# A change to a kernel

A Trainium2 kernel in raw Bass. Each change is traced through the code before it is run; then its result is given, and at the end why.

## The inputs

The reference program's inputs, by name, type and shape:

~~~text
L0_attn_a_x: float32 [1, 2048, 128]
L0_attn_a_Wq: float32 [128, 128]
L0_attn_a_Wk: float32 [128, 128]
L0_attn_a_Wv: float32 [128, 128]
L0_attn_a_Wo: float32 [128, 128]
L0_attn_b_qkv_w: float32 [128, 384]
L0_attn_b_qkv_b: float32 [384]
L0_attn_b_out_w: float32 [128, 128]
L0_attn_b_out_b: float32 [128]
L0_ffn_ln1_g: float32 [128]
L0_ffn_ln1_b: float32 [128]
L0_ffn_Wqkv: float32 [128, 384]
L0_ffn_bqkv: float32 [384]
L0_ffn_Wo: float32 [128, 128]
L0_ffn_bo: float32 [128]
L0_ffn_ln2_g: float32 [128]
L0_ffn_ln2_b: float32 [128]
L0_ffn_gate_w: float32 [128, 8]
L0_ffn_W1: float32 [8, 128, 512]
L0_ffn_b1: float32 [8, 512]
L0_ffn_W2: float32 [8, 512, 128]
L0_ffn_b2: float32 [8, 128]
L0_ffn_rW1: float32 [128, 512]
L0_ffn_rb1: float32 [512]
L0_ffn_rW2: float32 [512, 128]
L0_ffn_rb2: float32 [128]
L0_ffn_coef_w: float32 [128, 2]
L0_ffn_coef_b: float32 [2]
~~~

## The kernel

This version passes the check below. Parts that the changes do not touch are left out, as marked.

~~~python
from contextlib import ExitStack
import concourse.bass as bass
from concourse import mybir
from concourse.alu_op_type import AluOpType as ALU
F32, BF16 = mybir.dt.float32, mybir.dt.bfloat16
ACT = mybir.ActivationFunctionType
AX = mybir.AxisListType
P = 128
T, D, H, DH = 2048, 128, 16, 8
TILES = T // P
CHUNK = 512
CT = CHUNK // P
CHUNKS = T // CHUNK
QUAD = 4
QUADS = H // QUAD
PAIRS = H // 2
SLOT = 64
MCOL = 48
FFN, EXPERTS = 512, 8
NE = EXPERTS + 1
FC = FFN // P
SCALE = DH ** -0.5
MASKED = -1e30
UNIT = 1024
LEAD = 21
NQ = 4
Q_PARTS = (0, 0, 1, 1, 0, 2)
K_PARTS = (0, 1, 0, 1, 2, 0)
# ... lines 29 to 44 left out
    first = [next(i for i, u in enumerate(units) if u[0] == b) for b in range(NQ)]
# ... lines 46 to 66 left out
        sched.append(e)
    return keys, start, steps, len(units), sched[:LEAD + early], sched[LEAD + early:]
def build(nc, x, a_wq, a_wk, a_wv, a_wo, l_wqkv, l_bqkv, l_wo, l_bo, ln1_g, ln1_b, f_wqkv, f_bqkv,
          f_wo, f_bo, ln2_g, ln2_b, gate_w, w1, b1, w2, b2, rw1, rb1, rw2, rb2, coef_w, coef_b, out):
    top = ExitStack()
    def sb(name, cols, dt=F32, parts=P):
        return top.enter_context(nc.sbuf_tensor(name, [parts, cols], dt))
    def sem(name):
        return top.enter_context(nc.semaphore(name))
    made = {}
    def phase_sems(phase, names):
        if phase in made:
            with nc.Block() as block:
                @block.sync
                def _(sp):
                    for h in made[phase].values():
                        sp.sem_clear(h)
        else:
            made[phase] = {n: sem(f"{phase}_{n}") for n in names}
        return made[phase]
    X = sb("X", T)
    U = sb("U", T)
    XH = sb("XH", T)
    QT = sb("QT", TILES * H * SLOT, BF16)
    KT = sb("KT", PAIRS * T, BF16)
    V = sb("V", T)
    AR = sb("AR", 19456)
    W2S = sb("W2S", NE * FC * D)
    IDF = sb("IDF", P)
    IDB = sb("IDB", P, BF16)
    MQK = sb("MQK", P, BF16)
    MKQ = sb("MKQ", P, BF16)
    UPTO = sb("UPTO", P)
    ONES = sb("ONES", P)
    MHALF = sb("MHALF", TILES)
    AW = sb("AW", 4 * D)
    LW = sb("LW", 4 * D)
    FW = sb("FW", 4 * D)
    LB = sb("LB", 4 * D)
    FB = sb("FB", 4 * D)
    GB = sb("GB", 4)
    GC = sb("GC", EXPERTS + 2)
    GCB = sb("GCB", EXPERTS + 2)
    RANK = sb("RANK", EXPERTS)
    B1T = sb("B1T", NE * FC)
    B2S = sb("B2S", D, F32, NE)
    ST6 = sb("ST6", CT * 6)
    MV = sb("MV", CT * 2)
    VE = sb("VE", CT)
    RSTD = sb("RSTD", CT)
    MX = sb("MX", NQ * CT * QUAD * 2)
    NM = sb("NM", 2 * CT * QUAD)
    RC = sb("RC", CT * QUAD)
    PS = top.enter_context(nc.psum_tensor("PS", [P, 8 * 512], F32))
    def bank(i, n=1):
        return PS[:, 512 * i:512 * (i + n)]
    def arena(at, cols, dt=F32):
        words = cols if dt == F32 else cols // 2
        v = AR[:, at:at + words]
        return v if dt == F32 else v.bitcast(dt)
    s_in, s_cst, s_wt, s_wtc = sem("inputs_loaded"), sem("constants_made"), sem("a_weights_turned"), sem("a_weights_kept")
    RAW = arena(0, 4 * D)
    B1R = arena(512, P)
    with nc.Block() as block:
        @block.sync
        def _(sp):
            n = 0
# ... lines 134 to 147 left out
            for dst, src in loads:
                sp.dma_start(dst, src).then_inc(s_in, 16)
                n += 16
            sp.wait_ge(s_in, n)
        n_loads = 1 + 4 + 4 + 4 + 4 + 3 + 2 + 2 + NE
        @block.gpsimd
        def _(pool):
            pool.memset(IDF[:, :], 0.0).then_inc(s_cst, 1)
            pool.memset(ONES[:, :], 1.0).then_inc(s_cst, 1)
            pool.memset(MQK[:, :], 0.0).then_inc(s_cst, 1)
            pool.memset(MKQ[:, :], 0.0).then_inc(s_cst, 1)
            pool.memset(MHALF[:, :], -0.5).then_inc(s_cst, 1)
            pool.memset(GCB[:, 0:EXPERTS], 0.0).then_inc(s_cst, 1)
            for e in range(EXPERTS):
                pool.memset(RANK[:, e:e + 1], float(EXPERTS - e)).then_inc(s_cst, 1)
            pool.wait_ge(s_cst, 6 + EXPERTS)
            pool.affine_select(out=IDF[:, :], in_=IDF[:, :], compare_op=ALU.not_equal, fill=1.0, base=0,
                               pattern=[[-1, P]], channel_multiplier=1).then_inc(s_cst, 1)
            pool.affine_select(out=MQK[:, :], in_=MQK[:, :], compare_op=ALU.is_ge, fill=MASKED, base=0,
                               pattern=[[-1, P]], channel_multiplier=1).then_inc(s_cst, 1)
            pool.affine_select(out=MKQ[:, :], in_=MKQ[:, :], compare_op=ALU.is_ge, fill=MASKED, base=0,
                               pattern=[[1, P]], channel_multiplier=-1).then_inc(s_cst, 1)
            pool.affine_select(out=UPTO[:, :], in_=ONES[:, :], compare_op=ALU.is_ge, fill=0.0, base=0,
                               pattern=[[1, P]], channel_multiplier=-1).then_inc(s_cst, 1)
            pool.wait_ge(s_cst, 10 + EXPERTS)
            pool.tensor_copy(IDB[:, :], IDF[:, :]).then_inc(s_cst, 1)
        @block.tensor
        def _(pe):
            pe.wait_ge(s_cst, 10 + EXPERTS)
            pe.wait_ge(s_in, 16 * n_loads)
            for i in range(4):
                pe.transpose(bank(0)[:, D * i:D * i + D], RAW[:, D * i:D * i + D], IDF[:, :])
            n = NE * FC
            pe.transpose(bank(1)[:, 0:n], B1R[0:n, :], IDF[0:n, 0:n]).then_inc(s_wt, 1)
        @block.scalar
        def _(act):
            act.wait_ge(s_wt, 1)
            act.copy(AW[:, :], bank(0)).then_inc(s_wtc, 1)
            act.copy(B1T[:, :], bank(1)[:, 0:NE * FC]).then_inc(s_wtc, 1)
        @block.vector
        def _(dve):
            dve.memset(QT[:, :].bitcast(F32), 0.0).then_inc(s_wtc, 1)
    def norm_dve(dve, s, c, j, n, src, dst):
        k = n * c + j
        if k:
            dve.wait_ge(s["xh"], CT * k)
        for i in range(CT):
            dve.bn_stats(ST6[:, 6 * i:6 * i + 6], src[:, bass.ds((CT * c + i) * P, P)]).then_inc(s["st"], 1)
        dve.wait_ge(s["st"], CT * k + CT)
        for i in range(CT):
            dve.bn_aggr(MV[:, 2 * i:2 * i + 2], ST6[:, 6 * i:6 * i + 6]).then_inc(s["mv"], 1)
        dve.wait_ge(s["mv"], CT * k + CT)
        dve.wait_ge(s["rstd"], k + 1)
        for i in range(CT):
            dve.tensor_scalar(dst[:, bass.ds((CT * c + i) * P, P)], src[:, bass.ds((CT * c + i) * P, P)],
                              MV[:, 2 * i:2 * i + 1], RSTD[:, i:i + 1], ALU.subtract, ALU.mult).then_inc(s["xh"], 1)
    def norm_pool(pool, s, k):
        pool.wait_ge(s["mv"], CT * k + CT)
        if k:
            pool.wait_ge(s["xh"], CT * k)
        pool.tensor_scalar(VE[:, :], MV[:, :].rearrange("p (t two) -> p t two", two=2)[:, :, 1], 1e-5, None,
                           ALU.add).then_inc(s["ve"], 1)
        pool.wait_ge(s["ve"], k + 1)
        pool.tensor_tensor(RSTD[:, :], VE[:, :], MHALF[:, 0:CT], ALU.pow).then_inc(s["rstd"], 1)
    def prepare(kind):
        s = phase_sems("prepare", ("st", "mv", "ve", "rstd", "xh", "turned", "xt", "qkv", "qk", "v",
                                            "a0", "r1", "a1", "a2", "tok", "ktp", "kte", "e", "ones", "bias"))
        W = {"a": AW, "f": FW, "l": LW}[kind]
        B = {"a": None, "f": FB, "l": LB}[kind]
        norms = 2 if kind == "f" else 1
        KTOK = [arena(4096 * p // 2 * 1, 4096, BF16) for p in range(2)]
        QK = [arena(4096 + 1024 * p, 1024) for p in range(2)]
        R1 = [arena(6144 + 1024 * p, 1024) for p in range(2)]
        A = [[arena(8192 + 512 * (3 * p + i), 1024, BF16) for i in range(3)] for p in range(2)]
        XT = [arena(11264 + 512 * p, 512) for p in range(2)]
        TB = [bank(0), bank(1)]
        G = [bank(2, 3), bank(5, 3)]
        QF = KT[:, :].bitcast(F32)
# ... lines 226 to 393 left out
    def attention(causal):
# ... lines 395 to 398 left out
        PR = [arena(2048 * i, 2048) for i in range(2)]
        QM = [arena(4096 + 512 * b, 1024, BF16) for b in range(NQ)]
        QA = [arena(6144 + 1024 * b, QUAD * CHUNK, BF16) for b in range(NQ)]
        QB = [arena(10240 + 1024 * i, QUAD * CHUNK, BF16) for i in range(2)]
        CTX = arena(12288, 512)
        CN = arena(12800, 512)
        KC = arena(13312, 2 * T, BF16)
        KN = arena(15360, 2 * T, BF16)
        VC = arena(17408, TILES * QUAD * 32)
        parts = [-(-(CT * (b + 1) * P if causal else T) // UNIT) for b in range(NQ)]
        MB = [bank(0, 2), bank(2, 2)]
        SB = [bank(4), bank(5)]
        ACC, MISC = bank(6), bank(7)
# ... lines 412 to 414 left out
        before = {k: sum(j[0] == k for e in lead_in for j in e["jobs"]) for k in ("qa", "qb", "ctx")}
        EV = {"qa": "qae", "qb": "qbe", "ctx": "ctxe"}
# ... lines 417 to 497 left out
        seen_lead, _ = seen_before(lead_in, zero, zero)
        per = {"qa": NQ, "qb": NQ, "ctx": NQ}
        seen_body, seen_end = seen_before(body, before, per)
        def in_quad(e, last):
            keep = lambda x: not (last and x[0])
            return [u for u in e["units"] if keep(u)], [j for j in e["jobs"] if not (last and j[1])]
        def pe_products(pe, g, list_):
            for u, i in list_:
                pe_unit(pe, g, *u, in_next=u[0] == 1, only=i)
# ... lines 507 to 620 left out
        for st, e in enumerate(body):
# ... lines 622 to 650 left out
            pool.tensor_tensor(dst, cn, rc, ALU.mult).then_inc(s["done"], 1)
        with nc.Block() as block:
            @block.sync
            def _(sp):
                sp.dma_start(kv(KN), kv(KT[:, :])[:, 2:4, :]).then_inc(s["kn"], 16)
                with sp.Fori(0, QUADS - 2) as g:
                    sp.wait_ge(s["kc"], g + 2)
                    sp.wait_ge(s["score"], per_quad * (g + 1) + lead_units)
                    sp.dma_start(kv(KN), kv(KT[:, :])[:, bass.ds(2 * g + 4, 2), :]).then_inc(s["kn"], 16)
            @block.gpsimd
            def _(pool):
                pool.sem_inc(s["done"], 1)
                for b in range(NQ):
                    pool_stage(pool, 0, b)
                with pool.Fori(0, QUADS - 1) as g:
                    for b in range(NQ):
                        pool_stage(pool, g + 1, b)
                        pool_context(pool, g, b)
                for b in range(NQ):
                    pool_context(pool, QUADS - 1, b)
# ... lines 671 to 690 left out
            def _(act):
                for name in ("exp", "acc", "ctxe"):
                    act.sem_inc(s[name], 1)
                for e in lead_in:
                    for job in e["jobs"]:
                        act_job(act, 0, *job)
                with act.Fori(0, QUADS - 1) as g:
                    act_body(act, g, False)
                act_body(act, QUADS - 1, True)
            @block.tensor
            def _(pe):
                for name in ("pv", "ctx"):
                    pe.sem_inc(s[name], 1)
                pe.wait_ge(s["kc"], 1)
                pe.wait_ge(s["qset"], NQ + 2)
                for st, e in enumerate(lead_in):
                    for k, job in enumerate(e["jobs"]):
                        pe_job(pe, 0, *job, seen_lead[st][k])
                    for u in e["units"]:
                        pe_unit(pe, 0, *u, in_next=False)
                pe.wait_ge(s["vset"], 2)
                with pe.Fori(0, QUADS - 1) as g:
                    pe_body(pe, g, False)
                pe_body(pe, QUADS - 1, True)
    def project_out(W, dst_of, res):
        s = phase_sems("project", ("t", "te", "o", "oe"))
        CTT = [arena(512 * p, 512) for p in range(2)]
        with nc.Block() as block:
            @block.tensor
            def _(pe):
                def turn(c):
                    if c >= 2:
                        pe.wait_ge(s["te"], c - 1)
                    for i in range(CT):
                        ins = pe.transpose(bank(c % 2)[:, P * i:P * i + P], XH[:, (CT * c + i) * P:(CT * c + i + 1) * P], IDF[:, :])
                    ins.then_inc(s["t"], 1)
                turn(0)
                for c in range(CHUNKS):
                    if c + 1 < CHUNKS:
                        turn(c + 1)
                    pe.wait_ge(s["te"], c + 1)
                    if c >= 2:
                        pe.wait_ge(s["oe"], c - 1)
                    for i in range(CT):
                        ins = pe.matmul(bank(2 + c % 2)[:, P * i:P * i + P], CTT[c % 2][:, P * i:P * i + P], W, start=True, stop=True)
                    ins.then_inc(s["o"], 1)
            @block.scalar
            def _(act):
                for c in range(CHUNKS):
                    act.wait_ge(s["t"], c + 1)
                    if c >= 2:
                        act.wait_ge(s["o"], c - 1)
                    act.copy(CTT[c % 2], bank(c % 2)).then_inc(s["te"], 1)
            @block.vector
            def _(dve):
                for c in range(CHUNKS):
                    dve.wait_ge(s["o"], c + 1)
                    a = slice(CHUNK * c, CHUNK * c + CHUNK)
                    dve.tensor_tensor(dst_of[:, a], bank(2 + c % 2), res[:, a], ALU.add).then_inc(s["oe"], 1)
    def experts():
        s = phase_sems("experts", ("w", "st", "mv", "ve", "rstd", "xh", "t", "xt", "lg", "r", "ex", "sw",
                                            "stt", "sts", "b2", "h", "gelu", "y", "acc", "xx"))
        W1S = QT[:, :].bitcast(F32)
        W1R = arena(0, FFN)
        XTT = KT[:, :].bitcast(F32)[:, 0:T]
        HT = [KT[:, :].bitcast(F32)[:, T + 2048 * i:T + 2048 * (i + 1)] for i in range(2)]
        L = arena(512, TILES * 10)
        EX = arena(768, TILES * 10)
        G1 = arena(1024, TILES * 8)
        R = arena(1280, 16 * TILES)
        SW = arena(2048, TILES * NE)
        SWT = arena(2304, T)
        def w1(e, f):
            if e == EXPERTS:
                return W1R[:, P * f:P * f + P]
            return W1S[:, FFN * e + P * f:FFN * e + P * f + P]
        def v3(a, n):
            return a.rearrange("p (t n) -> p t n", n=n)
        def col(a):
            return a.unsqueeze(2)
        with nc.Block() as block:
            @block.sync
            def _(sp):
                sp.dma_start(W1S.rearrange("p (e f) -> p e f", f=FFN)[:, 0:EXPERTS, :], w1_in.rearrange("e p f -> p e f")).then_inc(s["w"], 16)
                sp.dma_start(W1R, rw1).then_inc(s["w"], 16)
            @block.gpsimd
            def _(pool):
                for c in range(CHUNKS):
                    norm_pool(pool, s, c)
                pool.tensor_tensor(X[:, :], X[:, :], U[:, :], ALU.add).then_inc(s["xx"], 1)
            @block.vector
            def _(dve):
                for c in range(CHUNKS):
                    norm_dve(dve, s, c, 0, 1, U, XH)
                n = [0]
                def then(ins):
                    n[0] += 1
                    ins.then_inc(s["r"], 1)
                    dve.wait_ge(s["r"], n[0])
                r = lambda i: R[:, 16 * i:16 * i + 16]
                dve.wait_ge(s["lg"], TILES)
                then(dve.tensor_tensor(v3(L, 10), v3(bank(4)[:, 0:160], 10), GCB[:, :].unsqueeze(1).to_broadcast([P, TILES, 10]), ALU.add))
                dve.tensor_reduce(r(0), v3(L, 10)[:, :, 0:8], AX.X, ALU.max)
# ... lines 794 to 797 left out
                then(dve.tensor_tensor(v3(G1, 8), v3(G1, 8), RANK[:, :].unsqueeze(1).to_broadcast([P, TILES, 8]), ALU.mult))
                then(dve.tensor_reduce(r(2), v3(G1, 8), AX.X, ALU.max))
                then(dve.tensor_tensor(v3(G1, 8), v3(G1, 8), col(r(2)).to_broadcast([P, TILES, 8]), ALU.is_equal))
                dve.wait_ge(s["ex"], 1)
                dve.tensor_reduce(r(3), v3(EX, 10)[:, :, 0:8], AX.X, ALU.add)
                then(dve.tensor_reduce(r(4), v3(EX, 10)[:, :, 8:10], AX.X, ALU.add))
                dve.reciprocal(r(5), r(3))
                then(dve.reciprocal(r(6), r(4)))
                then(dve.tensor_tensor(r(7), r(5), r(6), ALU.mult))
                then(dve.tensor_tensor(r(8), r(7), v3(EX, 10)[:, :, 8], ALU.mult))
                dve.tensor_tensor(v3(SW, NE)[:, :, 0:8], v3(G1, 8), col(r(8)).to_broadcast([P, TILES, 8]), ALU.mult)
                dve.tensor_tensor(v3(SW, NE)[:, :, 8], r(6), v3(EX, 10)[:, :, 9], ALU.mult).then_inc(s["sw"], 1)
                dve.wait_ge(s["sw"], 1)
                dve.wait_ge(s["xx"], 1)
                for c in range(CHUNKS):
                    dve.wait_ge(s["b2"], c + 1)
                    a = slice(CHUNK * c, CHUNK * c + CHUNK)
                    dve.tensor_tensor(X[:, a], X[:, a], bank(6 + c % 2), ALU.add).then_inc(s["acc"], 1)
                with dve.Fori(0, CHUNKS) as c:
                    for e in range(NE):
                        k = NE * c + e
                        dve.wait_ge(s["y"], 1 + k + 1)
                        dve.wait_ge(s["acc"], CHUNKS + k)
                        for i in range(CT):
                            a = bass.ds((CT * c + i) * P, P)
                            ins = dve.scalar_tensor_tensor(out=X[:, a], in0=bank(6 + e % 2)[:, P * i:P * i + P],
                                                           scalar=SW[:, bass.ds((CT * c + i) * NE + e, 1)], in1=X[:, a],
                                                           op0=ALU.mult, op1=ALU.add)
                        ins.then_inc(s["acc"], 1)
            @block.scalar
            def _(act):
                act.sem_inc(s["gelu"], 1)
                for c in range(CHUNKS):
                    act.wait_ge(s["t"], c + 1)
                    act.activation(XTT[:, CHUNK * c:CHUNK * c + CHUNK], bank(c % 2), ACT.Identity, bias=GB[:, 3:4],
                                   scale=GB[:, 2:3]).then_inc(s["xt"], 1)
                act.wait_ge(s["r"], 3)
                act.activation(EX, EX, ACT.Exp).then_inc(s["ex"], 1)
                for c in range(CHUNKS):
                    act.wait_ge(s["stt"], c + 1)
                    act.copy(SWT[0:NE, CHUNK * c:CHUNK * c + CHUNK], bank(2 + c % 2)[0:NE, :]).then_inc(s["sts"], 1)
                with act.Fori(0, CHUNKS) as c:
                    for e in range(NE):
                        k = NE * c + e
                        act.wait_ge(s["y"], 1 + NE * c + max(e - 1, 0))
                        for f in range(FC):
                            act.wait_ge(s["h"], FC * k + f + 1)
                            act.activation(HT[e % 2][:, CHUNK * f:CHUNK * f + CHUNK], bank(2 + f), ACT.Gelu,
                                           bias=B1T[:, FC * e + f:FC * e + f + 1]).then_inc(s["gelu"], 1)
            @block.tensor
            def _(pe):
                pe.sem_inc(s["y"], 1)
                for c in range(CHUNKS):
                    pe.wait_ge(s["xh"], CT * (c + 1))
                    if c >= 2:
                        pe.wait_ge(s["xt"], c - 1)
                    for i in range(CT):
                        ins = pe.transpose(bank(c % 2)[:, P * i:P * i + P], XH[:, (CT * c + i) * P:(CT * c + i + 1) * P], IDF[:, :])
                    ins.then_inc(s["t"], 1)
                for t in range(TILES):
                    if t % CT == 0:
                        pe.wait_ge(s["xt"], t // CT + 1)
                    pe.matmul(bank(4)[:, 10 * t:10 * t + 10], XTT[:, P * t:P * t + P], GC[:, :], start=True, stop=True).then_inc(s["lg"], 1)
                pe.wait_ge(s["sw"], 1)
                for c in range(CHUNKS):
                    if c >= 2:
                        pe.wait_ge(s["sts"], c - 1)
                    for i in range(CT):
                        t = CT * c + i
                        ins = pe.transpose(bank(2 + c % 2)[0:NE, P * i:P * i + P], SW[:, NE * t:NE * t + NE], IDF[:, :])
                    ins.then_inc(s["stt"], 1)
                for c in range(CHUNKS):
                    pe.wait_ge(s["sts"], c + 1)
                    if c >= 2:
                        pe.wait_ge(s["acc"], c - 1)
                    for i in range(CT):
                        t = CT * c + i
                        ins = pe.matmul(bank(6 + c % 2)[:, P * i:P * i + P], SWT[0:NE, P * t:P * t + P], B2S[:, :], start=True, stop=True)
                    ins.then_inc(s["b2"], 1)
                pe.wait_ge(s["w"], 32)
                pe.wait_ge(s["acc"], CHUNKS)
                def second(c, e):
                    k = NE * c + e
                    pe.wait_ge(s["gelu"], 1 + FC * k + FC)
                    pe.wait_ge(s["acc"], CHUNKS + NE * c + max(e - 1, 0))
                    for i in range(CT):
                        for f in range(FC):
                            ins = pe.matmul(bank(6 + e % 2)[:, P * i:P * i + P], HT[e % 2][:, CHUNK * f + P * i:CHUNK * f + P * i + P],
                                            W2S[:, (FC * e + f) * D:(FC * e + f + 1) * D], start=f == 0, stop=f == FC - 1)
                    ins.then_inc(s["y"], 1)
                with pe.Fori(0, CHUNKS) as c:
                    for e in range(NE):
                        k = NE * c + e
                        for f in range(FC):
                            if e == 0:
                                pe.wait_ge(s["gelu"], 1 + FC * k)
                            else:
                                pe.wait_ge(s["gelu"], 1 + FC * (k - 1) + f + 1)
                            pe.matmul(bank(2 + f), w1(e, f), XTT[:, bass.ds(CHUNK * c, CHUNK)], start=True, stop=True).then_inc(s["h"], 1)
                        if e:
                            second(c, e - 1)
                    second(c, NE - 1)
    w1_in = w1
    def linear_attention():
        s = phase_sems("linear", ("kv", "ks", "c", "prod", "red", "eps", "rcp", "o"))
        N = H * E1 * DH
        QF = KT[:, :].bitcast(F32).rearrange("p (c q i d) -> p c q i d", q=2, i=CT, d=D)
        V1 = QT[:, :].bitcast(F32)[:, 0:TILES * H * E1]
        KV = [arena(1280 * i, N) for i in range(2)]
        KS = [arena(2560 + 1280 * i, N) for i in range(2)]
        PROD = arena(5120, N)
        RED = arena(6400, H * E1)
        DEN = arena(6656, H)
        RDEN = arena(6688, H)
        C = [PS[:, 2048 * i:2048 * i + N] for i in range(2)]
        def hed(a):
            return a.rearrange("p (h e d) -> p h e d", e=E1, d=DH)
        with nc.Block() as block:
            @block.gpsimd
            def _(pool):
                pool.memset(KS[0], 0.0).then_inc(s["ks"], 1)
                for t in range(TILES):
                    i = t % 2
                    k = QF[:, t // CT, 1, t % CT, :].rearrange("p (h d) -> p h d", d=DH).unsqueeze(2).to_broadcast([P, H, E1, DH])
                    v = V1[:, H * E1 * t:H * E1 * (t + 1)].rearrange("p (h e) -> p h e", e=E1).unsqueeze(3).to_broadcast([P, H, E1, DH])
                    if t >= 2:
                        pool.wait_ge(s["c"], t - 1)
                    pool.tensor_tensor(hed(KV[i]), k, v, ALU.mult).then_inc(s["kv"], 1)
                    if t + 1 < TILES:
                        pool.wait_ge(s["kv"], t + 1)
                        if t >= 1:
                            pool.wait_ge(s["c"], t)
                        pool.wait_ge(s["ks"], t + 1)
                        pool.tensor_tensor(KS[1 - i], KS[i], KV[i], ALU.add).then_inc(s["ks"], 1)
            @block.tensor
            def _(pe):
                for t in range(TILES):
                    i = t % 2
                    pe.wait_ge(s["kv"], t + 1)
                    pe.wait_ge(s["ks"], t + 1)
                    if t >= 2:
                        pe.wait_ge(s["prod"], t - 1)
                    for a in range(0, N, 512):
                        b = min(a + 512, N)
                        pe.matmul(C[i][:, a:b], UPTO[:, :], KV[i][:, a:b], start=True, stop=False)
                        ins = pe.matmul(C[i][:, a:b], ONES[:, :], KS[i][:, a:b], start=False, stop=True)
                    ins.then_inc(s["c"], 1)
            @block.vector
            def _(dve):
                for t in range(TILES):
                    i = t % 2
                    q = QF[:, t // CT, 0, t % CT, :].rearrange("p (h d) -> p h d", d=DH).unsqueeze(2).to_broadcast([P, H, E1, DH])
                    dve.wait_ge(s["c"], t + 1)
                    dve.tensor_tensor(hed(PROD), hed(C[i]), q, ALU.mult).then_inc(s["prod"], 1)
                    dve.wait_ge(s["prod"], t + 1)
                    dve.tensor_reduce(RED, PROD.rearrange("p (n d) -> p n d", d=DH), AX.X, ALU.add).then_inc(s["red"], 1)
                    dve.wait_ge(s["red"], t + 1)
                    red = RED.rearrange("p (h e) -> p h e", e=E1)
                    dve.tensor_scalar(DEN, red[:, :, DH], 1e-6, None, ALU.add).then_inc(s["eps"], 1)
                    dve.wait_ge(s["eps"], t + 1)
                    dve.reciprocal(RDEN, DEN).then_inc(s["rcp"], 1)
                    dve.wait_ge(s["rcp"], t + 1)
                    dve.tensor_tensor(XH[:, P * t:P * t + P].rearrange("p (h d) -> p h d", d=DH), red[:, :, 0:DH],
                                      RDEN.unsqueeze(2).to_broadcast([P, H, DH]), ALU.mult).then_inc(s["o"], 1)
    def ffn():
        prepare("f")
        attention(False)
        project_out(FW[:, 3 * D:4 * D], U, U)
        experts()
    def restore_padding(tag):
        done = sem(tag)
        with nc.Block() as block:
            @block.vector
            def _(dve):
                dve.memset(QT[:, :].bitcast(F32), 0.0).then_inc(done, 1)
    prepare("a")
    attention(True)
    project_out(AW[:, 3 * D:4 * D], X, X)
    ffn()
    prepare("l")
    linear_attention()
    project_out(LW[:, 3 * D:4 * D], X, X)
    restore_padding("zero_q")
    ffn()
    s_out = sem("output_stored")
    with nc.Block() as block:
        @block.sync
        def _(sp):
            sp.dma_start(out.rearrange("b (t p) d -> p (b t) d", p=P), X[:, :].rearrange("p (t d) -> p t d", d=D)).then_inc(s_out, 16)
            sp.wait_ge(s_out, 16)
    top.close()
_INS = ["L0_attn_a_x", "L0_attn_a_Wq", "L0_attn_a_Wk", "L0_attn_a_Wv", "L0_attn_a_Wo", "L0_attn_b_qkv_w",
# ... lines 990 to 993 left out
def kernel(**inputs):
# ... lines 995 to 999 left out
    arrays, args = {}, []
    for name in _INS:
        a = _np.ascontiguousarray(inputs[name])
        arrays[f"in_{name}_dram"] = a
        args.append(nc.dram_tensor(f"in_{name}_dram", a.shape, _mybir.dt.from_np(a.dtype), kind="ExternalInput").ap())
    args.append(nc.dram_tensor("out_dram", (1, T, D), F32, kind="ExternalOutput").ap())
    build(nc, *args)
    r = _run(nc, [arrays], core_ids=[0])
    return r.results[0]["out_dram"]
~~~

## The check

Each version is built for the chip and then run in the instruction-level simulator with its race detector on. The run must end, and the outputs must be finite and agree with the reference within bounds. A version can fail by a data race, a semaphore race, a deadlock, NaN or inf, wrong values, a read of memory that it has not written, or a refusal by the build. The simulator fills memory that was never written with NaN and refuses most reads of bytes that still belong to an earlier tile.

## Change 1, to the kernel above

~~~diff
--- before.py
+++ after.py
@@ -3,6 +3,7 @@
 from concourse import mybir
 from concourse.alu_op_type import AluOpType as ALU
 F32, BF16 = mybir.dt.float32, mybir.dt.bfloat16
+I32, U32 = mybir.dt.int32, mybir.dt.uint32
 ACT = mybir.ActivationFunctionType
 AX = mybir.AxisListType
 P = 128
@@ -19,6 +20,7 @@
 FFN, EXPERTS = 512, 8
 NE = EXPERTS + 1
 FC = FFN // P
+SLOT_TILES = (TILES + EXPERTS - 1 + 1) // 2 * 2
 SCALE = DH ** -0.5
 MASKED = -1e30
 UNIT = 1024
@@ -67,7 +69,7 @@
         sched.append(e)
     return keys, start, steps, len(units), sched[:LEAD + early], sched[LEAD + early:]
 def build(nc, x, a_wq, a_wk, a_wv, a_wo, l_wqkv, l_bqkv, l_wo, l_bo, ln1_g, ln1_b, f_wqkv, f_bqkv,
-          f_wo, f_bo, ln2_g, ln2_b, gate_w, w1, b1, w2, b2, rw1, rb1, rw2, rb2, coef_w, coef_b, out):
+          f_wo, f_bo, ln2_g, ln2_b, gate_w, w1, b1, w2, b2, rw1, rb1, rw2, rb2, coef_w, coef_b, out, xs, ys):
     top = ExitStack()
     def sb(name, cols, dt=F32, parts=P):
         return top.enter_context(nc.sbuf_tensor(name, [parts, cols], dt))
@@ -110,6 +112,8 @@
     RANK = sb("RANK", EXPERTS)
     B1T = sb("B1T", NE * FC)
     B2S = sb("B2S", D, F32, NE)
+    NUM = sb("NUM", SLOT_TILES)
+    FULL = sb("FULL", TILES)
     ST6 = sb("ST6", CT * 6)
     MV = sb("MV", CT * 2)
     VE = sb("VE", CT)
@@ -127,6 +131,8 @@
     s_in, s_cst, s_wt, s_wtc = sem("inputs_loaded"), sem("constants_made"), sem("a_weights_turned"), sem("a_weights_kept")
     RAW = arena(0, 4 * D)
     B1R = arena(512, P)
+    ZERO = arena(1024, SLOT_TILES * D)
+    s_zero, s_slots = sem("zeros_made"), sem("slots_zeroed")
     with nc.Block() as block:
         @block.sync
         def _(sp):
@@ -148,7 +154,11 @@
             for dst, src in loads:
                 sp.dma_start(dst, src).then_inc(s_in, 16)
                 n += 16
+            sp.wait_ge(s_zero, 1)
+            sp.dma_start(xs.rearrange("(t p) d -> p t d", p=P), ZERO.rearrange("p (t d) -> p t d", d=D)).then_inc(s_slots, 16)
+            sp.wait_ge(s_slots, 16)
             sp.wait_ge(s_in, n)
+        n_set = 6 + EXPERTS + SLOT_TILES + TILES
         n_loads = 1 + 4 + 4 + 4 + 4 + 3 + 2 + 2 + NE
         @block.gpsimd
         def _(pool):
@@ -160,7 +170,11 @@
             pool.memset(GCB[:, 0:EXPERTS], 0.0).then_inc(s_cst, 1)
             for e in range(EXPERTS):
                 pool.memset(RANK[:, e:e + 1], float(EXPERTS - e)).then_inc(s_cst, 1)
-            pool.wait_ge(s_cst, 6 + EXPERTS)
+            for j in range(SLOT_TILES):
+                pool.memset(NUM[:, j:j + 1], float(j)).then_inc(s_cst, 1)
+            for j in range(TILES):
+                pool.memset(FULL[:, j:j + 1], float(P * j)).then_inc(s_cst, 1)
+            pool.wait_ge(s_cst, n_set)
             pool.affine_select(out=IDF[:, :], in_=IDF[:, :], compare_op=ALU.not_equal, fill=1.0, base=0,
                                pattern=[[-1, P]], channel_multiplier=1).then_inc(s_cst, 1)
             pool.affine_select(out=MQK[:, :], in_=MQK[:, :], compare_op=ALU.is_ge, fill=MASKED, base=0,
@@ -169,11 +183,11 @@
                                pattern=[[1, P]], channel_multiplier=-1).then_inc(s_cst, 1)
             pool.affine_select(out=UPTO[:, :], in_=ONES[:, :], compare_op=ALU.is_ge, fill=0.0, base=0,
                                pattern=[[1, P]], channel_multiplier=-1).then_inc(s_cst, 1)
-            pool.wait_ge(s_cst, 10 + EXPERTS)
+            pool.wait_ge(s_cst, n_set + 4)
             pool.tensor_copy(IDB[:, :], IDF[:, :]).then_inc(s_cst, 1)
         @block.tensor
         def _(pe):
-            pe.wait_ge(s_cst, 10 + EXPERTS)
+            pe.wait_ge(s_cst, n_set + 4)
             pe.wait_ge(s_in, 16 * n_loads)
             for i in range(4):
                 pe.transpose(bank(0)[:, D * i:D * i + D], RAW[:, D * i:D * i + D], IDF[:, :])
@@ -186,6 +200,7 @@
             act.copy(B1T[:, :], bank(1)[:, 0:NE * FC]).then_inc(s_wtc, 1)
         @block.vector
         def _(dve):
+            dve.memset(ZERO, 0.0).then_inc(s_zero, 1)
             dve.memset(QT[:, :].bitcast(F32), 0.0).then_inc(s_wtc, 1)
     def norm_dve(dve, s, c, j, n, src, dst):
         k = n * c + j
@@ -747,37 +762,85 @@
                     dve.wait_ge(s["o"], c + 1)
                     a = slice(CHUNK * c, CHUNK * c + CHUNK)
                     dve.tensor_tensor(dst_of[:, a], bank(2 + c % 2), res[:, a], ALU.add).then_inc(s["oe"], 1)
-    def experts():
-        s = phase_sems("experts", ("w", "st", "mv", "ve", "rstd", "xh", "t", "xt", "lg", "r", "ex", "sw",
-                                            "stt", "sts", "b2", "h", "gelu", "y", "acc", "xx"))
-        W1S = QT[:, :].bitcast(F32)
-        W1R = arena(0, FFN)
+    def experts(tag):
+        s = phase_sems("experts", ("w", "st", "mv", "ve", "rstd", "xh", "t", "xt", "lg", "r", "ex", "sw", "stt", "sts",
+                                   "b2", "h", "gelu", "y", "acc", "xx", "oh", "rank", "slot",
+                                   "w1c", "w2c", "ts", "xts", "hs", "gs", "ys", "yse", "stored", *(f"xs{g}" for g in range(SLOT_TILES // CT))))
+        s = {**s, "sent": sem(f"sent_{tag}"), **{f"got{c}": sem(f"got{c}_{tag}") for c in range(CHUNKS)}}
+        W1S = QT[:, :].bitcast(F32)[:, 0:EXPERTS * FFN]
         XTT = KT[:, :].bitcast(F32)[:, 0:T]
         HT = [KT[:, :].bitcast(F32)[:, T + 2048 * i:T + 2048 * (i + 1)] for i in range(2)]
+        W1R = arena(0, FFN)
         L = arena(512, TILES * 10)
         EX = arena(768, TILES * 10)
         G1 = arena(1024, TILES * 8)
         R = arena(1280, 16 * TILES)
-        SW = arena(2048, TILES * NE)
-        SWT = arena(2304, T)
-        def w1(e, f):
-            if e == EXPERTS:
-                return W1R[:, P * f:P * f + P]
-            return W1S[:, FFN * e + P * f:FFN * e + P * f + P]
+        SW = arena(1536, TILES * NE)
+        TMP = arena(1792, TILES * 8)
+        PAD = EXPERTS * EXPERTS
+        RS = [arena(2048 + 192 * i, PAD + TILES * 8) for i in range(2)]
+        NT = arena(2432, TILES * 8)
+        END = [arena(2560 + 16 * i, 16) for i in range(2)]
+        CMP = arena(2592, SLOT_TILES * 8)
+        EJ = arena(2784, SLOT_TILES)
+        EI = AR[:, 2816:2816 + SLOT_TILES].bitcast(I32)
+        IDX = AR[:, 2848:2848 + TILES].bitcast(U32)
+        SWT = arena(2880, T)
+        XSS = arena(4928, SLOT_TILES * D)
+        YSS = arena(8000, SLOT_TILES * D)
+        YG = XSS[:, 0:T]
+        XTS = arena(11072, SLOT_TILES * D)
+        W1C = [arena(14144 + 512 * i, FFN) for i in range(2)]
+        W2C = [arena(15168 + 512 * i, FFN) for i in range(2)]
+        HTS = [arena(16192 + 512 * i, FFN) for i in range(2)]
+        B1C = [arena(17216 + 4 * i, FC) for i in range(2)]
         def v3(a, n):
             return a.rearrange("p (t n) -> p t n", n=n)
         def col(a):
             return a.unsqueeze(2)
+        per = CT
+        LOADS = SLOT_TILES // per
+        EARLY = CHUNKS // 2
         with nc.Block() as block:
             @block.sync
             def _(sp):
-                sp.dma_start(W1S.rearrange("p (e f) -> p e f", f=FFN)[:, 0:EXPERTS, :], w1_in.rearrange("e p f -> p e f")).then_inc(s["w"], 16)
+                sp.dma_start(W1S.rearrange("p (e f) -> p e f", f=FFN), w1_in.rearrange("e p f -> p e f")).then_inc(s["w"], 16)
                 sp.dma_start(W1R, rw1).then_inc(s["w"], 16)
+                sp.wait_ge(s["sent"], 16 * TILES)
+                for i in range(LOADS):
+                    sp.dma_start(XSS[:, per * D * i:per * D * (i + 1)].rearrange("p (t d) -> p t d", d=D),
+                                 xs[P * per * i:P * per * (i + 1), :].rearrange("(t p) d -> p t d", p=P)).then_inc(s[f"xs{i}"], 16)
+                with sp.Fori(0, SLOT_TILES) as j:
+                    sp.wait_ge(s["yse"], 2 + j + 1)
+                    sp.dma_start(ys[bass.ds(j * P, P), :], YSS[:, bass.ds(j * D, D)]).then_inc(s["stored"], 16)
+                sp.wait_ge(s["stored"], 16 * SLOT_TILES)
             @block.gpsimd
             def _(pool):
                 for c in range(CHUNKS):
                     norm_pool(pool, s, c)
+                pool.memset(RS[0], 0.0).then_inc(s["oh"], 1)
+                pool.memset(RS[1], 0.0).then_inc(s["oh"], 1)
+                pool.memset(END[0], 0.0).then_inc(s["oh"], 1)
+                pool.memset(END[1], 0.0).then_inc(s["oh"], 1)
                 pool.tensor_tensor(X[:, :], X[:, :], U[:, :], ALU.add).then_inc(s["xx"], 1)
+                pool.wait_ge(s["slot"], 2)
+                for t in range(TILES):
+                    pool.indirect_dma_start(out=xs, out_offset=bass.IndirectOffsetOnAxis(ap=IDX[:, t:t + 1], axis=0),
+                                            in_=XH[:, P * t:P * t + P], in_offset=None).then_inc(s["sent"], 16)
+                with pool.Fori(0, SLOT_TILES // 2) as j2:
+                    for i in range(2):
+                        j = j2 * 2 + i
+                        e = pool.value_load(EI[0:1, bass.ds(j, 1)], min_val=0, max_val=EXPERTS - 1)
+                        pool.wait_ge(s["hs"], j + 1)
+                        pool.wait_ge(s["gs"], j + 1)
+                        pool.tensor_copy(W1C[i], W1S[:, bass.ds(e * FFN, FFN)]).then_inc(s["w1c"], 1)
+                        pool.tensor_copy(B1C[i], B1T[:, bass.ds(e * FC, FC)]).then_inc(s["w1c"], 1)
+                        pool.wait_ge(s["ys"], j + 1)
+                        pool.tensor_copy(W2C[i], W2S[:, bass.ds(e * (FC * D), FC * D)]).then_inc(s["w2c"], 1)
+                pool.wait_ge(s["stored"], 16 * SLOT_TILES)
+                for t in range(TILES):
+                    pool.indirect_dma_start(out=YG[:, P * t:P * t + P], out_offset=None, in_=ys,
+                                            in_offset=bass.IndirectOffsetOnAxis(ap=IDX[:, t:t + 1], axis=0)).then_inc(s[f"got{t // CT}"], 16)
             @block.vector
             def _(dve):
                 for c in range(CHUNKS):
@@ -798,6 +861,16 @@
                 then(dve.tensor_tensor(v3(G1, 8), v3(G1, 8), RANK[:, :].unsqueeze(1).to_broadcast([P, TILES, 8]), ALU.mult))
                 then(dve.tensor_reduce(r(2), v3(G1, 8), AX.X, ALU.max))
                 then(dve.tensor_tensor(v3(G1, 8), v3(G1, 8), col(r(2)).to_broadcast([P, TILES, 8]), ALU.is_equal))
+                dve.wait_ge(s["oh"], 4)
+                now = [v[:, PAD:PAD + TILES * 8] for v in RS]
+                then(dve.tensor_copy(now[0], G1))
+                a, step = 0, 1
+                while step < TILES:
+                    back = RS[a][:, PAD - 8 * step:PAD - 8 * step + TILES * 8]
+                    then(dve.tensor_tensor(now[1 - a], now[a], back, ALU.add))
+                    a, step = 1 - a, 2 * step
+                assert a == 0
+                dve.sem_inc(s["rank"], 1)
                 dve.wait_ge(s["ex"], 1)
                 dve.tensor_reduce(r(3), v3(EX, 10)[:, :, 0:8], AX.X, ALU.add)
                 then(dve.tensor_reduce(r(4), v3(EX, 10)[:, :, 8:10], AX.X, ALU.add))
@@ -807,46 +880,97 @@
                 then(dve.tensor_tensor(r(8), r(7), v3(EX, 10)[:, :, 8], ALU.mult))
                 dve.tensor_tensor(v3(SW, NE)[:, :, 0:8], v3(G1, 8), col(r(8)).to_broadcast([P, TILES, 8]), ALU.mult)
                 dve.tensor_tensor(v3(SW, NE)[:, :, 8], r(6), v3(EX, 10)[:, :, 9], ALU.mult).then_inc(s["sw"], 1)
-                dve.wait_ge(s["sw"], 1)
+                dve.wait_ge(s["rank"], 2)
+                rank, count = bank(5)[:, 0:TILES * 8], bank(5)[:, TILES * 8:TILES * 8 + 8]
+                then(dve.tensor_tensor(v3(NT, TILES), col(count).to_broadcast([P, 8, TILES]),
+                                       FULL[:, 0:TILES].unsqueeze(1).to_broadcast([P, 8, TILES]), ALU.is_gt))
+                then(dve.tensor_reduce(END[0][:, 8:16], v3(NT, TILES), AX.X, ALU.add))
+                for i, step in enumerate((1, 2, 4)):
+                    then(dve.tensor_tensor(END[1 - i % 2][:, 8:16], END[i % 2][:, 8:16], END[i % 2][:, 8 - step:16 - step], ALU.add))
+                then(dve.scalar_tensor_tensor(out=v3(TMP, 8), in0=END[1][:, 7:15].unsqueeze(1).to_broadcast([P, TILES, 8]),
+                                              scalar=float(P), in1=v3(rank, 8), op0=ALU.mult, op1=ALU.add))
+                then(dve.tensor_tensor(TMP, TMP, G1, ALU.mult))
+                then(dve.tensor_reduce(r(9), v3(TMP, 8), AX.X, ALU.add))
+                dve.tensor_scalar(IDX, r(9), -1.0, None, ALU.add).then_inc(s["slot"], 1)
+                then(dve.tensor_tensor(v3(CMP, 8), END[1][:, 8:16].unsqueeze(1).to_broadcast([P, SLOT_TILES, 8]),
+                                       col(NUM[:, 0:SLOT_TILES]).to_broadcast([P, SLOT_TILES, 8]), ALU.is_le))
+                then(dve.tensor_reduce(EJ, v3(CMP, 8), AX.X, ALU.add))
+                dve.tensor_scalar(EI, EJ, float(EXPERTS - 1), None, ALU.min).then_inc(s["slot"], 1)
                 dve.wait_ge(s["xx"], 1)
                 for c in range(CHUNKS):
                     dve.wait_ge(s["b2"], c + 1)
                     a = slice(CHUNK * c, CHUNK * c + CHUNK)
                     dve.tensor_tensor(X[:, a], X[:, a], bank(6 + c % 2), ALU.add).then_inc(s["acc"], 1)
-                with dve.Fori(0, CHUNKS) as c:
-                    for e in range(NE):
-                        k = NE * c + e
-                        dve.wait_ge(s["y"], 1 + k + 1)
-                        dve.wait_ge(s["acc"], CHUNKS + k)
-                        for i in range(CT):
-                            a = bass.ds((CT * c + i) * P, P)
-                            ins = dve.scalar_tensor_tensor(out=X[:, a], in0=bank(6 + e % 2)[:, P * i:P * i + P],
-                                                           scalar=SW[:, bass.ds((CT * c + i) * NE + e, 1)], in1=X[:, a],
-                                                           op0=ALU.mult, op1=ALU.add)
-                        ins.then_inc(s["acc"], 1)
+                def residual(c):
+                    dve.wait_ge(s["y"], c + 1)
+                    dve.wait_ge(s["acc"], CHUNKS)
+                    for i in range(CT):
+                        t = CT * c + i
+                        a = slice(t * P, (t + 1) * P)
+                        ins = dve.scalar_tensor_tensor(out=X[:, a], in0=bank(6 + c % 2)[:, P * i:P * i + P],
+                                                       scalar=SW[:, t * NE + EXPERTS:t * NE + NE], in1=X[:, a],
+                                                       op0=ALU.mult, op1=ALU.add)
+                    ins.then_inc(s["acc"], 1)
+                for c in range(EARLY):
+                    residual(c)
+                dve.sem_inc(s["yse"], 2)
+                with dve.Fori(0, SLOT_TILES // 2) as j2:
+                    for i in range(2):
+                        j = j2 * 2 + i
+                        dve.wait_ge(s["ys"], 2 + j + 1)
+                        dve.tensor_copy(YSS[:, bass.ds(j * D, D)], bank(4 + i)[:, 0:D]).then_inc(s["yse"], 1)
+                for c in range(EARLY, CHUNKS):
+                    residual(c)
+                dve.wait_ge(s["acc"], 2 * CHUNKS)
+                for t in range(TILES):
+                    if t % CT == 0:
+                        dve.wait_ge(s[f"got{t // CT}"], 16 * CT)
+                    a = slice(P * t, P * t + P)
+                    ins = dve.scalar_tensor_tensor(out=X[:, a], in0=YG[:, a], scalar=R[:, 8 * 16 + t:8 * 16 + t + 1], in1=X[:, a],
+                                                   op0=ALU.mult, op1=ALU.add)
+                ins.then_inc(s["acc"], 1)
             @block.scalar
             def _(act):
-                act.sem_inc(s["gelu"], 1)
                 for c in range(CHUNKS):
                     act.wait_ge(s["t"], c + 1)
                     act.activation(XTT[:, CHUNK * c:CHUNK * c + CHUNK], bank(c % 2), ACT.Identity, bias=GB[:, 3:4],
                                    scale=GB[:, 2:3]).then_inc(s["xt"], 1)
                 act.wait_ge(s["r"], 3)
                 act.activation(EX, EX, ACT.Exp).then_inc(s["ex"], 1)
-                for c in range(CHUNKS):
+                def sw_turned(c):
                     act.wait_ge(s["stt"], c + 1)
                     act.copy(SWT[0:NE, CHUNK * c:CHUNK * c + CHUNK], bank(2 + c % 2)[0:NE, :]).then_inc(s["sts"], 1)
-                with act.Fori(0, CHUNKS) as c:
-                    for e in range(NE):
-                        k = NE * c + e
-                        act.wait_ge(s["y"], 1 + NE * c + max(e - 1, 0))
-                        for f in range(FC):
-                            act.wait_ge(s["h"], FC * k + f + 1)
-                            act.activation(HT[e % 2][:, CHUNK * f:CHUNK * f + CHUNK], bank(2 + f), ACT.Gelu,
-                                           bias=B1T[:, FC * e + f:FC * e + f + 1]).then_inc(s["gelu"], 1)
+                for c in range(CHUNKS):
+                    sw_turned(c)
+                def gelu(c):
+                    if c >= 2:
+                        act.wait_ge(s["y"], c - 1)
+                    for f in range(FC):
+                        act.wait_ge(s["h"], FC * c + f + 1)
+                        act.activation(HT[c % 2][:, CHUNK * f:CHUNK * f + CHUNK], bank(2 + f % 2), ACT.Gelu,
+                                       bias=B1T[:, FC * EXPERTS + f:FC * EXPERTS + f + 1]).then_inc(s["gelu"], 1)
+                def gelu_slots(j, i):
+                    act.wait_ge(s["hs"], 2 + j + 1)
+                    act.wait_ge(s["ys"], j + 1)
+                    for f in range(FC):
+                        ins = act.activation(HTS[i][:, P * f:P * f + P], bank(2 + i)[:, P * f:P * f + P], ACT.Gelu, bias=B1C[i][:, f:f + 1])
+                    ins.then_inc(s["gs"], 1)
+                for c in range(EARLY):
+                    gelu(c)
+                act.sem_inc(s["gs"], 2)
+                for g in range(LOADS):
+                    act.wait_ge(s["ts"], g + 1)
+                    act.activation(XTS[:, per * P * g:per * P * (g + 1)], bank(g % 2), ACT.Identity, bias=GB[:, 3:4],
+                                   scale=GB[:, 2:3]).then_inc(s["xts"], 1)
+                with act.Fori(0, SLOT_TILES // 2) as j2:
+                    for i in range(2):
+                        gelu_slots(j2 * 2 + i, i)
+                for c in range(EARLY, CHUNKS):
+                    gelu(c)
             @block.tensor
             def _(pe):
-                pe.sem_inc(s["y"], 1)
+                pe.sem_inc(s["ys"], 2)
+                pe.sem_inc(s["hs"], 2)
                 for c in range(CHUNKS):
                     pe.wait_ge(s["xh"], CT * (c + 1))
                     if c >= 2:
@@ -858,6 +982,12 @@
                     if t % CT == 0:
                         pe.wait_ge(s["xt"], t // CT + 1)
                     pe.matmul(bank(4)[:, 10 * t:10 * t + 10], XTT[:, P * t:P * t + P], GC[:, :], start=True, stop=True).then_inc(s["lg"], 1)
+                pe.wait_ge(s["rank"], 1)
+                done = RS[0]
+                pe.matmul(bank(5)[:, 0:TILES * 8], UPTO[:, :], G1, start=True, stop=False)
+                pe.matmul(bank(5)[:, 0:TILES * 8], ONES[:, :], done[:, PAD - 8:PAD - 8 + TILES * 8], start=False, stop=True)
+                pe.matmul(bank(5)[:, TILES * 8:TILES * 8 + 8], ONES[:, :], done[:, PAD + TILES * 8 - 8:PAD + TILES * 8],
+                          start=True, stop=True).then_inc(s["rank"], 1)
                 pe.wait_ge(s["sw"], 1)
                 for c in range(CHUNKS):
                     if c >= 2:
@@ -875,28 +1005,59 @@
                         ins = pe.matmul(bank(6 + c % 2)[:, P * i:P * i + P], SWT[0:NE, P * t:P * t + P], B2S[:, :], start=True, stop=True)
                     ins.then_inc(s["b2"], 1)
                 pe.wait_ge(s["w"], 32)
-                pe.wait_ge(s["acc"], CHUNKS)
-                def second(c, e):
-                    k = NE * c + e
-                    pe.wait_ge(s["gelu"], 1 + FC * k + FC)
-                    pe.wait_ge(s["acc"], CHUNKS + NE * c + max(e - 1, 0))
+                def first(c):
+                    for f in range(FC):
+                        k = FC * c + f
+                        if k >= 2:
+                            pe.wait_ge(s["gelu"], k - 1)
+                        pe.matmul(bank(2 + f % 2), W1R[:, P * f:P * f + P], XTT[:, CHUNK * c:CHUNK * (c + 1)], start=True, stop=True).then_inc(s["h"], 1)
+                def second(c):
+                    pe.wait_ge(s["gelu"], FC * c + FC)
+                    pe.wait_ge(s["acc"], CHUNKS + max(c - 1, 0))
                     for i in range(CT):
                         for f in range(FC):
-                            ins = pe.matmul(bank(6 + e % 2)[:, P * i:P * i + P], HT[e % 2][:, CHUNK * f + P * i:CHUNK * f + P * i + P],
-                                            W2S[:, (FC * e + f) * D:(FC * e + f + 1) * D], start=f == 0, stop=f == FC - 1)
+                            ins = pe.matmul(bank(6 + c % 2)[:, P * i:P * i + P], HT[c % 2][:, CHUNK * f + P * i:CHUNK * f + P * i + P],
+                                            W2S[:, (FC * EXPERTS + f) * D:(FC * EXPERTS + f + 1) * D], start=f == 0, stop=f == FC - 1)
                     ins.then_inc(s["y"], 1)
-                with pe.Fori(0, CHUNKS) as c:
-                    for e in range(NE):
-                        k = NE * c + e
-                        for f in range(FC):
-                            if e == 0:
-                                pe.wait_ge(s["gelu"], 1 + FC * k)
-                            else:
-                                pe.wait_ge(s["gelu"], 1 + FC * (k - 1) + f + 1)
-                            pe.matmul(bank(2 + f), w1(e, f), XTT[:, bass.ds(CHUNK * c, CHUNK)], start=True, stop=True).then_inc(s["h"], 1)
-                        if e:
-                            second(c, e - 1)
-                    second(c, NE - 1)
+                def hidden(j, i):
+                    pe.wait_ge(s["w1c"], j * 2 + 2)
+                    pe.wait_ge(s["gs"], j + 1)
+                    for f in range(FC):
+                        ins = pe.matmul(bank(2 + i)[:, P * f:P * f + P], W1C[i][:, P * f:P * f + P], XTS[:, bass.ds(j * P, P)], start=True, stop=True)
+                    ins.then_inc(s["hs"], 1)
+                def output(j, i):
+                    pe.wait_ge(s["w2c"], j + 1)
+                    pe.wait_ge(s["gs"], 2 + j + 1)
+                    pe.wait_ge(s["yse"], j + 1)
+                    for f in range(FC):
+                        ins = pe.matmul(bank(4 + i)[:, 0:D], HTS[i][:, P * f:P * f + P], W2C[i][:, P * f:P * f + P], start=f == 0, stop=f == FC - 1)
+                    ins.then_inc(s["ys"], 1)
+                for c in range(EARLY):
+                    first(c)
+                    if c:
+                        second(c - 1)
+                second(EARLY - 1)
+                for g in range(LOADS):
+                    pe.wait_ge(s[f"xs{g}"], 16)
+                    if g >= 2:
+                        pe.wait_ge(s["xts"], g - 1)
+                    for i in range(per):
+                        ins = pe.transpose(bank(g % 2)[:, P * i:P * i + P], XSS[:, (per * g + i) * P:(per * g + i + 1) * P], IDF[:, :])
+                    ins.then_inc(s["ts"], 1)
+                pe.wait_ge(s["xts"], LOADS)
+                hidden(0, 0)
+                with pe.Fori(0, SLOT_TILES // 2 - 1) as j2:
+                    for i in range(2):
+                        hidden(j2 * 2 + i + 1, 1 - i)
+                        output(j2 * 2 + i, i)
+                hidden(SLOT_TILES - 1, 1)
+                output(SLOT_TILES - 2, 0)
+                output(SLOT_TILES - 1, 1)
+                for c in range(EARLY, CHUNKS):
+                    first(c)
+                    if c > EARLY:
+                        second(c - 1)
+                second(CHUNKS - 1)
     w1_in = w1
     def linear_attention():
         s = phase_sems("linear", ("kv", "ks", "c", "prod", "red", "eps", "rcp", "o"))
@@ -959,11 +1120,11 @@
                     dve.wait_ge(s["rcp"], t + 1)
                     dve.tensor_tensor(XH[:, P * t:P * t + P].rearrange("p (h d) -> p h d", d=DH), red[:, :, 0:DH],
                                       RDEN.unsqueeze(2).to_broadcast([P, H, DH]), ALU.mult).then_inc(s["o"], 1)
-    def ffn():
+    def ffn(tag):
         prepare("f")
         attention(False)
         project_out(FW[:, 3 * D:4 * D], U, U)
-        experts()
+        experts(tag)
     def restore_padding(tag):
         done = sem(tag)
         with nc.Block() as block:
@@ -973,12 +1134,12 @@
     prepare("a")
     attention(True)
     project_out(AW[:, 3 * D:4 * D], X, X)
-    ffn()
+    ffn("first")
     prepare("l")
     linear_attention()
     project_out(LW[:, 3 * D:4 * D], X, X)
     restore_padding("zero_q")
-    ffn()
+    ffn("second")
     s_out = sem("output_stored")
     with nc.Block() as block:
         @block.sync
@@ -1003,6 +1164,7 @@
         arrays[f"in_{name}_dram"] = a
         args.append(nc.dram_tensor(f"in_{name}_dram", a.shape, _mybir.dt.from_np(a.dtype), kind="ExternalInput").ap())
     args.append(nc.dram_tensor("out_dram", (1, T, D), F32, kind="ExternalOutput").ap())
-    build(nc, *args)
+    slots = [nc.dram_tensor(n, (SLOT_TILES * P, D), F32).ap() for n in ("slot_in_dram", "slot_out_dram")]
+    build(nc, *args, *slots)
     r = _run(nc, [arrays], core_ids=[0])
     return r.results[0]["out_dram"]
~~~

### Trace

1. The hunks in order.
   - New dtypes, `SLOT_TILES = (16+8-1+1)//2*2 = 24`, DRAM arguments `xs`, `ys`.
   - SBUF `NUM` (24), `FULL` (16); `ZERO = arena(1024, 3072)`, semaphores `s_zero`, `s_slots`, a DMA zeroing `xs`.
   - 40 more Pool memsets; waits become `n_set`, `n_set + 4`; a DVE memset of `ZERO`.
   - `experts(tag)`: new arena layout, 18 more phase semaphores, 5 per tag.
   - SP reloads sorted rows and stores `ys`; Pool scatters, copies one expert's weights per slot tile, gathers.
   - DVE adds scans, slot numbers, `residual`, evacuation and the final add; ACT and PE get loops over slots, banks 0 to 7.
   - `ffn(tag)`; two DRAM tensors.

2. Setup. Pool increments before the wait: 6+8+24+16 = 54 = `n_set`. Four selects make 58, which PE awaits. `RAW` and `B1R` end at word 640, below `ZERO` at 1024. DVE writes `ZERO`, SP waits `s_zero`, then waits `s_slots`, so the zeros have landed before the block ends.

3. Does SBUF still fit? X, U, XH 24576; QT 32768; KT 32768; V 8192; AR 77824; W2S 18432: 194560. IDF, UPTO, ONES 1536, the three bf16 constants 768, MHALF 64, five 4*D weights and biases 10240, GB to B2S 784, ST6 to RC 864: 208816. The new 160 give 208976 against about 212992 usable. It fits.

4. Arena overlaps. L 512-672, EX 768-928, G1 1024-1152, R 1280-1536, SW to 1680, TMP 1792-1920, RS 2048-2432, NT to 2560, END to 2592, CMP to 2784, EJ to 2808, EI 2816-2840, IDX 2848-2864, SWT 2880-4928, XSS to 8000, YSS to 11072, XTS to 14144, W1C to 15168, W2C to 16192, HTS to 17216, B1C to 17224, under 19456. Only `YG` shares words, with XSS, deliberately.

5. Rank arithmetic. `RS` pads are 64 words; the largest shift is 8*8 = 64. Steps 1, 2, 4, 8 make four flips, so `a == 0`. Pool zeroes both RS and both END, and DVE waits `oh` 4, all the increments there are. `UPTO` keeps free >= partition, so its product is an inclusive count within a tile; `done[:, PAD-8:...]` is the exclusive tile prefix. Count goes to columns 128-135 of bank 5 after the first group's `stop`. The Trainium skill's PSUM page says `first_mm` clears bits, not data, so the rank survives.

6. Slot arithmetic. `NT` sums to ceil(count/128). Scan steps 1, 2, 4 end in `END[1]`, and `[7:15]` starts with the pad zero, so it is the exclusive start. IDX = 128*start + rank - 1. At most 16+7 = 23 tiles are used, so rows stay below 3072. EI counts ends <= j, capped at 7. Each vector operation has at most one tensor input in PSUM, and `then` waits between dependent ones.

7. `rank` has two incrementing engines. DVE adds 1 after its waits; PE awaits 1 and adds the second on its last matmul; DVE awaits 2. The first value cannot come from PE, so no ambiguity.

8. Removed `dve.wait_ge(s["sw"], 1)`: does a residual read SW unordered? DVE first waits `b2`, issued by PE after its own `sw` wait. Closed transitively.

9. Does Pool read `W1S` before the w1 DMA lands? Pool never waits `w`, and `hs` starts at 2 from PE's first instructions. `pool.wait_ge(s["gs"], j + 1)` needs 1 at j=0, and `act.sem_inc(s["gs"], 2)` follows `gelu(0..1)`, whose `wait_ge(s["h"], ...)` needs PE matmuls issued after `pe.wait_ge(s["w"], 32)`. The DMA is therefore ahead of the copy.

10. That `sem_inc` is not a completion of ACT's gelus. Can `hidden(0)` overwrite bank 2 under them? PE's `second(1)` has already waited `gelu >= 8`, every early gelu. Bank 3 closes likewise.

11. Slot loop guards, j=0, 1, 12, 23. Pool's W1C needs `hs >= j+1`: with start 2 that means `hidden(j-2)` complete, so 13 at j=12. `gs >= j+1` frees B1C; `ys >= j+1` frees W2C after `output(j-2)`. PE `hidden(j)` needs w1c 2j+2, exactly the copies through j, and gs j+1 for bank 2+i. `output(j)` needs gs j+3, gelu j itself, and yse j+1, the evacuation of j-2. ACT's HTS needs ys j+1. Each counter has a single incrementing engine.

12. Deadlock? PE order is hidden 0, hidden 1, output 0, hidden 2, output 1. Hidden 2 needs Pool past W2C of j=1 (ys >= 2, preset) and W1C of j=2 (hs 3, gs 3, from hidden 0 and gelu 0). Gelu 0 needs neither. Hidden 3 needs W2C of j=2, ys 3, from output 0, already issued. The last trip j2=10 runs hidden 21, output 20, hidden 22, output 21; the tail runs hidden 23, outputs 22, 23. Every index occurs once.

13. Order between engines outside the loop. Pool does `xx` before waiting `slot`; DVE raises slot 2 before waiting `xx`. SP waits `sent` 256; PE waits each `xs{g}`. DVE starts evacuation after residuals 0 and 1, whose `y` PE gives before its slots. No circle appears.

14. Banks 0, 1 for sorted transposes: PE has waited all `xt`, and `xts >= g-1` frees each bank. Banks 4, 5 held logits and rank: `yse` is preset by DVE only after `then` completed those reads. Banks 6, 7: `second(c)` waits acc 4, 4, 5, 6, matching the read two chunks back. `first(2)` waits only gelu 7 to 10, but `output(23)` waited gs 26, so the slot gelus have left banks 2, 3.

15. DRAM and gather. SP stores after yse j+3, evacuation j. Pool gathers after stored 384, all 24. YG overwrites XSS only after PE's transposes, which precede every output. `got` waits 64 for four DMAs per chunk; `acc >= 8` precedes the final add. Padding rows hold zeros or the first pass's finite data.

16. Repeat call. `phase_sems` clears the named ones between blocks; `sent` and `got` are fresh. `w1_in` is unaffected by removing local `w1`. `restore_padding` is kept.

17. Hidden lines in `experts` are in no hunk of the diff, so they are unaltered. Whether `value_load` clamps is unseen; dynamic slices are plainly used, and their builder detail is unseen. The riskiest access is Pool's `W1S` read, closed by the `gs` wait. No fault stands, so a pass is forecast.

Verdict before the run: it passes the check (chance of passing: 77 in 100).

### Result

The version passed the check.

## Why change 1 passed

A near version failed with a semaphore race:

~~~text
SemaphoreRace: PE (I-14288) waits for semaphore $177 experts_xs >= 16, which can be met by SP (I-13580) (incremented it to 16) and also by SP (I-13585) (incremented it to 96): on hardware the wait may pass after either.
~~~

From that version to this one (the hunks that bear on the fault; 2 others are left out):

~~~diff
--- before.py
+++ after.py
@@ -763,8 +763,9 @@
                     a = slice(CHUNK * c, CHUNK * c + CHUNK)
                     dve.tensor_tensor(dst_of[:, a], bank(2 + c % 2), res[:, a], ALU.add).then_inc(s["oe"], 1)
-    def experts():
+    def experts(tag):
         s = phase_sems("experts", ("w", "st", "mv", "ve", "rstd", "xh", "t", "xt", "lg", "r", "ex", "sw", "stt", "sts",
-                                   "b2", "h", "gelu", "y", "acc", "xx", "oh", "rank", "slot", "gen", "sent", "xs",
-                                   "w1c", "w2c", "ts", "xts", "hs", "gs", "ys", "yse", "stored", "got"))
+                                   "b2", "h", "gelu", "y", "acc", "xx", "oh", "rank", "slot",
+                                   "w1c", "w2c", "ts", "xts", "hs", "gs", "ys", "yse", "stored", *(f"xs{g}" for g in range(SLOT_TILES // CT))))
+        s = {**s, "sent": sem(f"sent_{tag}"), **{f"got{c}": sem(f"got{c}_{tag}") for c in range(CHUNKS)}}
         W1S = QT[:, :].bitcast(F32)[:, 0:EXPERTS * FFN]
         XTT = KT[:, :].bitcast(F32)[:, 0:T]
@@ -809,5 +810,5 @@
                 for i in range(LOADS):
                     sp.dma_start(XSS[:, per * D * i:per * D * (i + 1)].rearrange("p (t d) -> p t d", d=D),
-                                 xs[P * per * i:P * per * (i + 1), :].rearrange("(t p) d -> p t d", p=P)).then_inc(s["xs"], 16)
+                                 xs[P * per * i:P * per * (i + 1), :].rearrange("(t p) d -> p t d", p=P)).then_inc(s[f"xs{i}"], 16)
                 with sp.Fori(0, SLOT_TILES) as j:
                     sp.wait_ge(s["yse"], 2 + j + 1)
@@ -840,5 +841,5 @@
                 for t in range(TILES):
                     pool.indirect_dma_start(out=YG[:, P * t:P * t + P], out_offset=None, in_=ys,
-                                            in_offset=bass.IndirectOffsetOnAxis(ap=IDX[:, t:t + 1], axis=0)).then_inc(s["got"], 16)
+                                            in_offset=bass.IndirectOffsetOnAxis(ap=IDX[:, t:t + 1], axis=0)).then_inc(s[f"got{t // CT}"], 16)
             @block.vector
             def _(dve):
@@ -923,5 +924,6 @@
                 dve.wait_ge(s["acc"], 2 * CHUNKS)
                 for t in range(TILES):
-                    dve.wait_ge(s["got"], 16 * (t + 1))
+                    if t % CT == 0:
+                        dve.wait_ge(s[f"got{t // CT}"], 16 * CT)
                     a = slice(P * t, P * t + P)
                     ins = dve.scalar_tensor_tensor(out=X[:, a], in0=YG[:, a], scalar=R[:, 8 * 16 + t:8 * 16 + t + 1], in1=X[:, a],
@@ -1037,5 +1039,5 @@
                 second(EARLY - 1)
                 for g in range(LOADS):
-                    pe.wait_ge(s["xs"], 16 * (g + 1))
+                    pe.wait_ge(s[f"xs{g}"], 16)
                     if g >= 2:
                         pe.wait_ge(s["xts"], g - 1)
~~~

The fragile place is the reload of the sorted rows. SP issues `LOADS` = 24 // 4 = 6 DMAs with no wait between them, while PE consumes the groups one at a time. In the near version all six did `.then_inc(s["xs"], 16)` and PE waited `16 * (g + 1)`. The message says PE's wait for `experts_xs >= 16` can be met by the increment to 16 and also by the one to 96, six times 16.

The deciding rule is in the message and in the Trainium skill's DMA page: the completions of DMAs in flight are not ordered with one another, and early engine completions of a later one can fill the count of an earlier one. A total of 16 therefore need not mean that group 0 landed.

In the passing version load `i` increments only `s[f"xs{i}"]`, and PE waits `pe.wait_ge(s[f"xs{g}"], 16)`, that semaphore's full total.

The gathers change alike: four DMAs share `got{c}`, and DVE waits `16 * CT` = 64, all four, where it once waited `16 * (t + 1)` on one `got`. The message does not name `got`, so a race there is likely but not run. `sent` (256) and `stored` (384) are safely shared, since their waits ask for the whole count.

On a chip. No chip run of this version is shown, and a pass in the simulator leaves that open.

The trace in hindsight. The forecast was right. The nearest to deciding it are step 13, "PE waits each `xs{g}`", and step 15, "`got` waits 64 for four DMAs per chunk". Both numbers hold, but neither step says why a running count on one semaphore would fail, so the real risk is closed only in passing; step 17 names the `W1S` read as riskiest instead. Step 17's "`value_load` clamps" is a guess about `min_val` and `max_val`. The pass shows that the checker found no fault in the slot-loop guards of steps 11 and 12 or the bank reuse of step 14.

To carry over. Where several DMAs are in flight and a consumer takes their results piece by piece, check that each wait counts every increment of its semaphore that is ordered neither after the wait nor after the increments it counts; a running count over transfers with no such order does not say which transfer landed.
